# A change to a kernel

A Trainium2 kernel in Tile for eight cores. Each change is traced through the code before it is run; then its result is given, and at the end why.

## The kernel

This version passes the check below.

~~~python
from concourse import mybir
import concourse.bass as bass
BF = mybir.dt.bfloat16
F32 = mybir.dt.float32
ACT = mybir.ActivationFunctionType
ALU = mybir.AluOpType
ENG = mybir.EngineType
CORES = ("core_a", "core_b", "hbm")
def input_shard_spec():
    return {"adj": (CORES, None), "x": (CORES, None), "L0_gnn_h": (CORES, None)}
def kernel(tc, ins, outs):
    nc = tc.nc
    adj, x, h = ins["adj"], ins["x"], ins["L0_gnn_h"]
    out = outs[0]
    def rows(ap):
        return ap.rearrange("(p t) f -> p (t f)", t=8)
    adj_v = adj.rearrange("(m b e) (R q k) -> b R e q m k", m=128, b=4, e=2, R=8, q=4)
    out_v = out.rearrange("(R p t) f -> p R (t f)", R=8, p=128, t=8)
    with (
        tc.sbuf_pool(name="big", bufs=1) as big,
        tc.sbuf_pool(name="land", bufs=5) as land,
        tc.sbuf_pool(name="const", bufs=1) as cp,
        tc.sbuf_pool(name="work", bufs=2) as wp,
        tc.sbuf_pool(name="gates", bufs=1) as gp,
        tc.psum_pool(name="psl1", bufs=1) as psl1,
        tc.psum_pool(name="psl0", bufs=2) as psl0,
        tc.psum_pool(name="psg", bufs=1) as psg,
        tc.psum_pool(name="pst", bufs=2) as pst,
    ):
        T = [big.tile([128, 32, 256], F32, name=f"T{b}") for b in range(4)]
        H0 = [big.tile([128, 8, 256], BF, name=f"H0_{k}") for k in range(4)]
        M1 = [big.tile([128, 8, 128], BF, name=f"M1_{t}") for t in range(8)]
        PIECES = [(0, 2), (2, 2), (4, 2), (6, 1), (7, 1)]
        Y = [H0[t // 2][:, :, (t % 2) * 128 : (t % 2 + n) * 128] for t, n in PIECES]
        xo = cp.tile([128, 8, 128], BF, name="xo")
        x_rows = rows(x)
        for k in range(2):
            nc.sync.dma_start(
                out=xo[:, 4 * k : 4 * k + 4, :].rearrange("p t f -> p (t f)"), in_=x_rows[:, 512 * k : 512 * k + 512]
            )
        ho = cp.tile([128, 8, 128], BF, name="ho")
        h0 = cp.tile([128, 8, 128], BF, name="h0")
        eps = cp.tile([128, 1], F32, name="eps")
        warm = cp.tile([128, 1], F32, name="warm")
        def stats(src, n, tag):
            st = wp.tile([128, n, 6], F32, name=f"st{tag}")
            mv = wp.tile([128, n, 2], F32, name=f"mv{tag}")
            for t in range(n):
                nc.vector.bn_stats(out=st[:, t, :], in_=src[:, t, :])
            for t in range(n):
                nc.vector.bn_aggr(out=mv[:, t, :], in_=st[:, t, :])
            return mv
        with (
            tc.collective(
                replica_groups=[list(range(8))], shared_outs=[t[:] for t in H0 + M1], sems=17
            ) as cc,
            tc.manual_schedule(engines={ENG.PE, ENG.DVE, ENG.Activation, ENG.Pool}),
        ):
            def gather(k, dst, src):
                n = cc.remote_dma_broadcast_einops(dst, src, remote_sem=cc.sems[k], repeat="R p c -> S p R c")
                cc.wait_inc(cc.sems[k], n, acquire=[dst])
            def load(k):
                t, R = divmod(k, 8)
                b, e = divmod(t, 2)
                A = land.tile([128, 4, 256], BF, name="A")
                nc.sync.dma_start(out=A[:], in_=adj_v[b, R, e])
                nc.vector.transpose(
                    out=T[b][:, 4 * R : 4 * R + 4, 128 * e : 128 * e + 128].rearrange("p c (r s) -> p s c r", s=4),
                    in_=A[:].rearrange("p s k -> p (s k)").bitcast(F32).rearrange("p (s r c) -> p s c r", s=4, c=4),
                )
            nc.vector.memset(eps[:], 1e-5)
            nc.vector.memset(warm[:], 1.0)
            nc.scalar.activation(warm[:], warm[:], ACT.Sqrt)
            def ln0_stats(k):
                mv = stats(xo[:, 2 * k : 2 * k + 2, :], 2, f"a{k}")
                sd = wp.tile([128, 2], F32, name=f"sd{k}")
                nc.scalar.activation(sd[:], mv[:, :, 1], ACT.Sqrt, bias=eps[:])
                return mv, sd
            def ln0_apply(k, mv, sd):
                rs = wp.tile([128, 2], F32, name=f"rs{k}")
                nc.vector.reciprocal(out=rs[:], in_=sd[:])
                hk = h0[:, 2 * k : 2 * k + 2, :]
                if k % 2 == 0:
                    for t in range(2):
                        nc.vector.tensor_scalar(
                            out=hk[:, t, :], in0=xo[:, 2 * k + t, :], scalar1=mv[:, t, 0:1], scalar2=rs[:, t : t + 1],
                            op0=ALU.subtract, op1=ALU.mult,
                        )
                    nc.vector.tensor_scalar_max(out=hk, in0=hk, scalar1=0.0)
                else:
                    nn = wp.tile([128, 2], F32, name=f"nn{k}")
                    nc.vector.scalar_tensor_tensor(
                        out=nn[:], in0=mv[:, :, 0], scalar=-1.0, in1=rs[:], op0=ALU.mult, op1=ALU.mult
                    )
                    for t in range(2):
                        nc.scalar.activation(
                            hk[:, t, :], xo[:, 2 * k + t, :], ACT.Relu, bias=nn[:, t : t + 1], scale=rs[:, t : t + 1]
                        )
                gather(k, H0[k][:], hk.rearrange("p t f -> p (t f)"))
            s0, s1 = ln0_stats(0), ln0_stats(1)
            ln0_apply(0, *s0)
            s2 = ln0_stats(2)
            ln0_apply(1, *s1)
            s3 = ln0_stats(3)
            ln0_apply(2, *s2)
            ln0_apply(3, *s3)
            nc.scalar.activation(warm[:], warm[:], ACT.Sigmoid)
            wn = cp.tile([128, 8, 128], BF, name="wn")
            wt = cp.tile([128, 8, 128], BF, name="wt")
            bias = cp.tile([128, 4], F32, name="bias")
            idf = cp.tile([128, 128], F32, name="idf")
            idb = cp.tile([128, 128], BF, name="idb")
            nc.gpsimd.memset(idf[:], 0.0)
            nc.gpsimd.affine_select(
                out=idf[:], in_=idf[:], compare_op=ALU.not_equal, fill=1.0, base=0,
                pattern=[[-1, 128]], channel_multiplier=1,
            )
            nc.gpsimd.memset(wn[:, 7, :], 0.0)
            nc.gpsimd.dma_start(out=ho[:].rearrange("p t f -> p (t f)"), in_=rows(h))
            nc.gpsimd.dma_start(out=wn[:, 0, :], in_=ins["L1_gnn_W_msg"][:, :])
            nc.gpsimd.dma_start(out=wn[:, 1:4, :], in_=ins["L1_gnn_W_ih"].rearrange("(t p) f -> p t f", p=128))
            nc.gpsimd.dma_start(out=wn[:, 4:7, :], in_=ins["L1_gnn_W_hh"].rearrange("(t p) f -> p t f", p=128))
            nc.gpsimd.dma_start(out=wn[0:3, 7, :], in_=ins["L1_gnn_b_ih"].rearrange("(o p) -> o p", o=3))
            nc.gpsimd.dma_start(out=wn[3:6, 7, :], in_=ins["L1_gnn_b_hh"].rearrange("(o p) -> o p", o=3))
            nc.gpsimd.dma_start(out=wn[6:7, 7, :], in_=ins["L1_gnn_b_msg"].rearrange("(o p) -> o p", o=1))
            wmT = wt[:, 0, :]
            wihT = [wt[:, 1 + i, :] for i in range(3)]
            whhT = [wt[:, 4 + i, :] for i in range(3)]
            bcol = cp.tile([128, 7], F32, name="bcol")
            b_r, b_z = bias[:, 0:1], bias[:, 1:2]
            b_in, b_hn, b_msg = bcol[:, 2:3], bcol[:, 5:6], bcol[:, 6:7]
            def weight_transposes():
                for t in range(8):
                    tp = pst.tile([128, 512], F32, name="tp")
                    tpb = tp[:].bitcast(BF)[:, 0:128]
                    nc.tensor.transpose(tpb, wn[:, t, :], idb[:])
                    if t < 7:
                        nc.scalar.copy(out=wt[:, t, :], in_=tpb)
                    else:
                        nc.scalar.copy(out=bcol[:], in_=tpb[:, 0:7])
                nc.gpsimd.tensor_add(out=bias[:, 0:2], in0=bcol[:, 0:2], in1=bcol[:, 3:5])
            base = cp.tile([128, 8, 128], F32, name="base")
            x1 = base
            h1 = cp.tile([128, 8, 128], BF, name="h1")
            h1T = cp.tile([128, 8, 128], BF, name="h1T")
            acc1t = [psl1.tile([128, 512], F32, name=f"acc1_{b}") for b in range(2)]
            acc1 = [acc1t[b % 2][:, (b // 2) * 256 : (b // 2) * 256 + 256] for b in range(4)]
            def adjT(b, R, c, e):
                return T[b][:, 4 * R + c, :].bitcast(BF).rearrange("p (i e)->p i e", e=2)[:, :, e]
            def l0_mm(t, R, acc, js):
                b, e = divmod(t, 2)
                for j in js:
                    nc.tensor.matmul(
                        acc[:, 0:128], lhsT=adjT(b, R, j // 2, j % 2)[:, e * 128 : e * 128 + 128],
                        rhs=H0[j // 2][:, R, (j % 2) * 128 : (j % 2) * 128 + 128],
                        start=(R == 0 and j == 0), stop=(R == 7 and j == 7), skip_group_check=True,
                    )
            mhalf = cp.tile([128, 1], F32, name="mhalf")
            nc.gpsimd.memset(mhalf[:], -0.5)
            def post(t, acc):
                xt = x1[:, t, :]
                nc.vector.scalar_tensor_tensor(
                    out=xt, in0=acc[:, 0:128], scalar=0.9, in1=xt, op0=ALU.mult, op1=ALU.add
                )
                mv = stats(x1[:, t : t + 1, :], 1, "b")
                ve = wp.tile([128, 1], F32, name="ve")
                nc.vector.tensor_scalar_add(out=ve[:], in0=mv[:, 0, 1:2], scalar1=1e-5)
                rp = wp.tile([128, 1], F32, name="rp")
                nc.gpsimd.tensor_tensor(out=rp[:], in0=ve[:], in1=mhalf[:], op=ALU.pow)
                nm = wp.tile([128, 1], F32, name="nm")
                nc.vector.tensor_scalar_mul(out=nm[:], in0=mv[:, 0, 0:1], scalar1=-1.0)
                nn = wp.tile([128, 1], F32, name="nn")
                nc.gpsimd.tensor_mul(out=nn[:], in0=nm[:], in1=rp[:])
                nc.scalar.activation(h1[:, t, :], xt, ACT.Relu, bias=nn[:], scale=rp[:])
            def m_tr(t):
                tp = pst.tile([128, 512], F32, name="tp")
                tpb = tp[:].bitcast(BF)[:, 0:128]
                nc.tensor.transpose(tpb, h1[:, t, :], idb[:])
                nc.scalar.copy(out=h1T[:, t, :], in_=tpb)
            def m_mm(t):
                mp = pst.tile([128, 512], F32, name="tp")
                nc.tensor.matmul(mp[:, 0:128], lhsT=h1T[:, t, :], rhs=wmT, start=True, stop=True)
                m = wp.tile([128, 128], BF, name="m")
                nc.scalar.copy(out=m[:], in_=mp[:, 0:128])
                gather(4 + t, M1[t][:], m[:])
            opened = set()
            def l1_mm(t, b, half, sub=None, last=False):
                c, e = divmod(t, 2)
                lo, hi = (0, 256) if sub is None else (128 * sub, 128 * sub + 128)
                for R in range(4 * half, 4 * half + 4):
                    nc.tensor.matmul(
                        acc1[b][:, lo:hi], lhsT=M1[t][:, R, :], rhs=adjT(b, R, c, e)[:, lo:hi],
                        start=(b % 2 not in opened), stop=(last and R == 4 * half + 3), skip_group_check=True,
                    )
                    opened.add(b % 2)
            def gru_pre(i):
                t, n = PIECES[i]
                w = 128 * n
                if i in (0, 2):
                    ga = psg.tile([128, 512], F32, name="ga")
                    gb = psg.tile([128, 512], F32, name="gb")
                else:
                    ga = psl0.tile([128, 512], F32, name="acc0")
                    gb = psl0.tile([128, 512], F32, name="acc0") if n == 2 else None
                hT = h1T[:, t : t + n, :].rearrange("p t f -> p (t f)")
                if n == 2:
                    g = [ga[:, 0:w], ga[:, w : 2 * w], gb[:, 0:w], gb[:, w : 2 * w]]
                else:
                    g = [ga[:, k * w : k * w + w] for k in range(4)]
                nc.tensor.matmul(g[0], lhsT=whhT[0], rhs=hT, start=True, stop=False, skip_group_check=True)
                nc.tensor.matmul(g[1], lhsT=whhT[1], rhs=hT, start=False, stop=False, skip_group_check=True)
                nc.tensor.matmul(g[3], lhsT=whhT[2], rhs=hT, start=(n == 2), stop=True, skip_group_check=True)
                return g, hT
            def l1_msg(i):
                t, n = PIECES[i]
                w = 128 * n
                msg = wp.tile([128, w], BF, name=f"msg{n}")
                o = 128 * (t % 2)
                nc.scalar.activation(msg[:], acc1[t // 2][:, o : o + w], ACT.Relu, bias=b_msg)
                return msg
            def l1_gates(i, g, hT, msg):
                t, n = PIECES[i]
                for k in (0, 2, 1):
                    nc.tensor.matmul(g[k], lhsT=wihT[k], rhs=msg[:], start=False, stop=True, skip_group_check=True)
                r, z, zc, zh, n2, nn, p1 = [
                    gp.tile([128, 128 * n], dt, name=f"{nm}{n}")
                    for nm, dt in (
                        ("gr", F32), ("gz", F32), ("gzc", F32), ("gzh", BF), ("gn2", F32), ("gnn", F32), ("gp1", BF)
                    )
                ]
                nc.scalar.activation(r[:], g[0], ACT.Sigmoid, bias=b_r)
                nc.vector.scalar_tensor_tensor(out=n2[:], in0=g[3], scalar=b_hn, in1=r[:], op0=ALU.add, op1=ALU.mult)
                nc.scalar.activation(z[:], g[1], ACT.Sigmoid, bias=b_z)
                nc.vector.tensor_add(out=n2[:], in0=n2[:], in1=g[2])
                nc.scalar.activation(nn[:], n2[:], ACT.Tanh, bias=b_in)
                nc.vector.tensor_scalar(out=zc[:], in0=z[:], scalar1=-1.0, scalar2=1.0, op0=ALU.mult, op1=ALU.add)
                nc.vector.tensor_mul(out=zh[:], in0=z[:], in1=hT)
                nc.vector.tensor_mul(out=p1[:], in0=nn[:], in1=zc[:])
                return zh, p1
            def l1_out(i, zh, p1):
                t, n = PIECES[i]
                tp = pst.tile([128, 512], F32, name="tp")
                for k, s in enumerate((zh, p1)):
                    for e in range(n):
                        nc.tensor.matmul(
                            tp[:, e * 128 : e * 128 + 128], lhsT=s[:, e * 128 : e * 128 + 128], rhs=idb[:],
                            start=(k == 0 and e == 0), stop=(k == 1), skip_group_check=True,
                        )
                yb = wp.tile([128, n, 128], BF, name=f"yb{n}")
                nc.vector.tensor_add(
                    out=yb[:], in0=tp[:, 0 : 128 * n].rearrange("p (t f) -> p t f", t=n), in1=x1[:, t : t + n, :]
                )
                gather(12 + i, Y[i], yb[:].rearrange("p t f -> p (t f)"))
                nc.sync.dma_start(out=out_v[:, :, 128 * t : 128 * (t + n)], in_=Y[i])
            ahead = list(range(64))
            def load_to(k):
                while ahead and ahead[0] <= k:
                    load(ahead.pop(0))
            LEAD = 2
            UNIT = 0.53
            units = [(t, b, half) for b in range(4) for t in range(8) for half in range(2)]
            now, ready = 12.0, {}
            def arrive(k):
                return 10.5 + 6.0 + 0.8 * max(0, k - 5) + 0.75 * max(0, k // 8 - 1)
            def fill_unit():
                for u in units:
                    t, b, half = u
                    if t < 7 and ready.get(t, 1e9) <= now and arrive(16 * b + 8 + 4 * half + 3) <= now:
                        units.remove(u)
                        l1_mm(*u)
                        return True
                return False
            load_to(2)
            nc.vector.tensor_copy(out=idb[:], in_=idf[:])
            load_to(4)
            tenth = cp.tile([128, 8, 128], F32, name="tenth")
            nc.gpsimd.tensor_scalar_mul(out=tenth[:], in0=ho[:], scalar1=0.1)
            nc.gpsimd.tensor_add(out=base[:], in0=tenth[:], in1=xo[:])
            accs, pending = {}, []
            def run_pending():
                nonlocal now
                for p in list(pending):
                    if p[0] <= now:
                        pending.remove(p)
                        p[1](*p[2:])
                        now += 0.07
            HEAD = 6
            for t in range(8):
                acc = psl0.tile([128, 512], F32, name="acc0")
                if t == 0:
                    load_to(HEAD)
                    for q in range(4):
                        for R in range(HEAD):
                            l0_mm(0, R, acc, (2 * q, 2 * q + 1))
                            now += 0.14
                    weight_transposes()
                    now = max(now, arrive(HEAD))
                for R in range(8):
                    if t == 0 and R < HEAD:
                        continue
                    k = 8 * t + R
                    load_to(k + LEAD)
                    while now < arrive(k):
                        run_pending()
                        if fill_unit():
                            now += UNIT
                        else:
                            now += 0.1
                    run_pending()
                    l0_mm(t, R, acc, range(8))
                    now += UNIT
                post(t, acc)
                pending.append((now + 2.6, m_tr, t))
                pending.append((now + 3.4, m_mm, t))
                ready[t] = now + 8.5
            while now < ready[7]:
                run_pending()
                if fill_unit():
                    now += UNIT
                else:
                    now += 0.1
            print("left", len(units), now, ready)
            for p in pending:
                p[1](*p[2:])
            rest = [u for u in units if u[0] < 7]
            def l1_rest(b, n=99):
                for u in [u for u in rest if u[1] == b][:n]:
                    l1_mm(*u)
                    rest.remove(u)
            def l1_last(i):
                t, n = PIECES[i]
                l1_rest(t // 2)
                for half in range(2):
                    l1_mm(7, t // 2, half, None if n == 2 else t % 2, half == 1)
                return l1_msg(i)
            msgs, pre, st = {}, {}, {}
            msgs[0] = l1_last(0)
            pre[0] = gru_pre(0)
            l1_rest(3, 3)
            msgs[1] = l1_last(1)
            st[0] = l1_gates(0, *pre[0], msgs[0])
            pre[1] = gru_pre(1)
            l1_rest(3, 3)
            msgs[2] = l1_last(2)
            st[1] = l1_gates(1, *pre[1], msgs[1])
            l1_rest(3)
            l1_out(0, *st[0])
            pre[2] = gru_pre(2)
            msgs[3] = l1_last(3)
            st[2] = l1_gates(2, *pre[2], msgs[2])
            l1_out(1, *st[1])
            pre[3] = gru_pre(3)
            msgs[4] = l1_last(4)
            st[3] = l1_gates(3, *pre[3], msgs[3])
            l1_out(2, *st[2])
            pre[4] = gru_pre(4)
            st[4] = l1_gates(4, *pre[4], msgs[4])
            l1_out(3, *st[3])
            l1_out(4, *st[4])
~~~

## The check

Each version is built for the chip and then run in the instruction-level simulator with its race detector on. The run must end, and the outputs must be finite and agree with the reference within bounds. A version can fail by a data race, a semaphore race, a deadlock, NaN or inf, wrong values, a read of memory that it has not written, or a refusal by the build. The simulator fills memory that was never written with NaN and refuses most reads of bytes that still belong to an earlier tile. Tile gives a tile its slot at its first write; tiles of one tag take their slots in the order in which the code first writes them, while other ready work may be reordered; a deadlock over slots is found when the kernel is built. The race detector takes semaphore waits and drains, with what follows from them, as order. Queue order serves between TensorE's matmuls and transposes, except in the row-tile case below; on another engine it does not order a compute instruction's write after an earlier compute instruction's read, whatever the distance. It also counts as data races, when nothing orders them, two engines on one PSUM bank and 32-partition quadrant, reads included; two matmuls from different row tiles of one tiling mode into one bank and quadrant; and two Pool instructions in which different Q7 cores both read or both write the same 16 partitions, the cores being counted from each operand's start partition. A wait on an engine's compute instruction covers its earlier compute instructions. Most reads of SBUF or PSUM bytes last written under another tensor's name are refused, padding included.

## Change 1, to the kernel above

~~~diff
--- before.py
+++ after.py
@@ -18,7 +18,7 @@
     out_v = out.rearrange("(R p t) f -> p R (t f)", R=8, p=128, t=8)
     with (
         tc.sbuf_pool(name="big", bufs=1) as big,
-        tc.sbuf_pool(name="land", bufs=5) as land,
+        tc.sbuf_pool(name="land", bufs=7) as land,
         tc.sbuf_pool(name="const", bufs=1) as cp,
         tc.sbuf_pool(name="work", bufs=2) as wp,
         tc.sbuf_pool(name="gates", bufs=1) as gp,
@@ -116,21 +116,24 @@
                 pattern=[[-1, 128]], channel_multiplier=1,
             )
             nc.gpsimd.memset(wn[:, 7, :], 0.0)
-            nc.gpsimd.dma_start(out=ho[:].rearrange("p t f -> p (t f)"), in_=rows(h))
-            nc.gpsimd.dma_start(out=wn[:, 0, :], in_=ins["L1_gnn_W_msg"][:, :])
-            nc.gpsimd.dma_start(out=wn[:, 1:4, :], in_=ins["L1_gnn_W_ih"].rearrange("(t p) f -> p t f", p=128))
-            nc.gpsimd.dma_start(out=wn[:, 4:7, :], in_=ins["L1_gnn_W_hh"].rearrange("(t p) f -> p t f", p=128))
-            nc.gpsimd.dma_start(out=wn[0:3, 7, :], in_=ins["L1_gnn_b_ih"].rearrange("(o p) -> o p", o=3))
-            nc.gpsimd.dma_start(out=wn[3:6, 7, :], in_=ins["L1_gnn_b_hh"].rearrange("(o p) -> o p", o=3))
-            nc.gpsimd.dma_start(out=wn[6:7, 7, :], in_=ins["L1_gnn_b_msg"].rearrange("(o p) -> o p", o=1))
+            def side_loads(k):
+                if k == 8:
+                    nc.sync.dma_start(out=ho[:].rearrange("p t f -> p (t f)"), in_=rows(h))
+                    nc.sync.dma_start(out=wn[:, 0, :], in_=ins["L1_gnn_W_msg"][:, :])
+                if k == 24:
+                    nc.sync.dma_start(out=wn[:, 1:4, :], in_=ins["L1_gnn_W_ih"].rearrange("(t p) f -> p t f", p=128))
+                    nc.sync.dma_start(out=wn[:, 4:7, :], in_=ins["L1_gnn_W_hh"].rearrange("(t p) f -> p t f", p=128))
+                    nc.sync.dma_start(out=wn[0:3, 7, :], in_=ins["L1_gnn_b_ih"].rearrange("(o p) -> o p", o=3))
+                    nc.sync.dma_start(out=wn[3:6, 7, :], in_=ins["L1_gnn_b_hh"].rearrange("(o p) -> o p", o=3))
+                    nc.sync.dma_start(out=wn[6:7, 7, :], in_=ins["L1_gnn_b_msg"].rearrange("(o p) -> o p", o=1))
             wmT = wt[:, 0, :]
             wihT = [wt[:, 1 + i, :] for i in range(3)]
             whhT = [wt[:, 4 + i, :] for i in range(3)]
             bcol = cp.tile([128, 7], F32, name="bcol")
             b_r, b_z = bias[:, 0:1], bias[:, 1:2]
             b_in, b_hn, b_msg = bcol[:, 2:3], bcol[:, 5:6], bcol[:, 6:7]
-            def weight_transposes():
-                for t in range(8):
+            def weight_transposes(ts):
+                for t in ts:
                     tp = pst.tile([128, 512], F32, name="tp")
                     tpb = tp[:].bitcast(BF)[:, 0:128]
                     nc.tensor.transpose(tpb, wn[:, t, :], idb[:])
@@ -138,7 +141,8 @@
                         nc.scalar.copy(out=wt[:, t, :], in_=tpb)
                     else:
                         nc.scalar.copy(out=bcol[:], in_=tpb[:, 0:7])
-                nc.gpsimd.tensor_add(out=bias[:, 0:2], in0=bcol[:, 0:2], in1=bcol[:, 3:5])
+                if 7 in ts:
+                    nc.gpsimd.tensor_add(out=bias[:, 0:2], in0=bcol[:, 0:2], in1=bcol[:, 3:5])
             base = cp.tile([128, 8, 128], F32, name="base")
             x1 = base
             h1 = cp.tile([128, 8, 128], BF, name="h1")
@@ -255,13 +259,14 @@
             ahead = list(range(64))
             def load_to(k):
                 while ahead and ahead[0] <= k:
+                    side_loads(ahead[0])
                     load(ahead.pop(0))
-            LEAD = 2
+            LEAD = 4
             UNIT = 0.53
             units = [(t, b, half) for b in range(4) for t in range(8) for half in range(2)]
             now, ready = 12.0, {}
             def arrive(k):
-                return 10.5 + 6.0 + 0.8 * max(0, k - 5) + 0.75 * max(0, k // 8 - 1)
+                return 23.0 + 0.8 * (k - 5) + (k >= 8) * 1.0 + (k >= 24) * 1.2 + 0.73 * max(0, k // 8 - 1)
             def fill_unit():
                 for u in units:
                     t, b, half = u
@@ -273,9 +278,6 @@
             load_to(2)
             nc.vector.tensor_copy(out=idb[:], in_=idf[:])
             load_to(4)
-            tenth = cp.tile([128, 8, 128], F32, name="tenth")
-            nc.gpsimd.tensor_scalar_mul(out=tenth[:], in0=ho[:], scalar1=0.1)
-            nc.gpsimd.tensor_add(out=base[:], in0=tenth[:], in1=xo[:])
             accs, pending = {}, []
             def run_pending():
                 nonlocal now
@@ -293,7 +295,6 @@
                         for R in range(HEAD):
                             l0_mm(0, R, acc, (2 * q, 2 * q + 1))
                             now += 0.14
-                    weight_transposes()
                     now = max(now, arrive(HEAD))
                 for R in range(8):
                     if t == 0 and R < HEAD:
@@ -307,9 +308,17 @@
                         else:
                             now += 0.1
                     run_pending()
+                    if k == 30:
+                        weight_transposes(range(1, 8))
                     l0_mm(t, R, acc, range(8))
                     now += UNIT
+                    if R == 6:
+                        nc.vector.scalar_tensor_tensor(
+                            out=base[:, t, :], in0=ho[:, t, :], scalar=0.1, in1=xo[:, t, :], op0=ALU.mult, op1=ALU.add
+                        )
                 post(t, acc)
+                if t == 0:
+                    pending.append((now + 1.5, weight_transposes, [0]))
                 pending.append((now + 2.6, m_tr, t))
                 pending.append((now + 3.4, m_mm, t))
                 ready[t] = now + 8.5
~~~

### Trace

1. The diff, hunk by hunk.
   - Pool `land`: `bufs` goes from 5 to 7 (tag `A`, bf16 `[128, 4, 256]`).
   - Seven loads into `ho` and `wn` move from `nc.gpsimd` to `nc.sync`, inside `side_loads(k)` at k == 8 and k == 24.
   - `weight_transposes` takes a list `ts`; the `bias` add runs only if 7 is in it.
   - `load_to` calls `side_loads`, `LEAD` goes from 2 to 4, and `arrive` is a new formula.
   - `tenth` and its two Pool instructions go away.
   - `weight_transposes()` leaves the t == 0 head. Blocks 1..7 run at k == 30, and block 0 is pending after t == 0.
   - `base[:, t, :]` is written by one DVE instruction per t at R == 6.

2. Space. One `A` slot is 4*256*2 = 2048 bytes per partition, so two more cost 4096. The removed `tenth` was 8*128*4 = 4096 bytes. The net change is zero. No PSUM pool changes.

3. Is every side load issued before its reader in program order? `load_to(HEAD)` issues up to 6. At k = 6, `load_to(10)` reaches `ahead[0] == 8`, so `ho` and `wn[:, 0, :]` are traced there. The first `ho` read is `if R == 6` at t = 0, which is k = 6, after that call. At k = 20, `load_to(24)` traces the other five loads, and the reader is at k = 30. Both values 8 and 24 are popped exactly once from `range(64)`. Tile therefore sees the writer first and adds the waits.

4. Are these DMAs legal on the sync queue? The Trainium skill's DMA page says that a cast belongs to GpSimd only. `ho` and `wn` are BF. The printed code does not give the dtypes of `h` and the weights. `adj` and `x` already go by `nc.sync` into BF tiles, and the name holds `bf4812`, which points to bf16 inputs throughout. `setup_float32` leaves some doubt, since the old GpSimd route would also have carried a cast. The deciding input lines are left out, so this remains a residual risk.

5. `wn[:, 7, :]`: Pool's memset is traced before the three partial loads at k == 24, so Tile orders memset, then DMA into rows 0:3, 3:6 and 6:7. Rows 7..127 hold zeros. Transposing block 7 reads only written bytes.

6. Does `wmT` exist before `m_mm(0)`? After t = 0 the list gets `(now + 1.5, weight_transposes, [0])`, then `m_tr` at +2.6, then `m_mm` at +3.4. `run_pending` walks the list in insertion order and runs what is due, so block 0 comes first even if all three are due at once. `p[1](*p[2:])` passes `[0]` as `ts`. In this call 7 is absent, so no early `bias` add reads an unwritten `bcol`.

7. The other weights. `range(1, 8)` contains 7, so `bcol` is copied and `bias` added at k = 30 (t = 3, R = 6). `wihT`, `whhT`, `b_msg`, `b_r` and the rest are first used in `gru_pre(0)`, `l1_msg` and `l1_gates`, all after the t loop. k == 30 is certainly met, because the only `continue` needs t == 0. The transposes interrupt the accumulation group of t = 3, but they target `pst` tiles, and `acc` lies in `psl0`. The skill's PSUM page says that a clear reaches only the output's own bank; two live tiles do not share one. The group survives.

8. `base`. Does every row block get its value before `post(t)`? R == 6 occurs for every t; at t = 0, R = 6 equals `HEAD` and is not skipped. `post(t)` follows R = 7. The instruction takes bf16 `ho` and `xo` from SBUF at partition 0 and writes fp32: 0.1*ho + xo, the same sum as before. `post` adds 0.9*acc. `stats` reads only `x1[:, t:t+1, :]`, and `l1_out` reads blocks after their posts. Nothing else names `tenth`. DVE's write then read of `base` is a same-engine RAW, which Tile tracks.

9. Can the new `arrive` make `fill_unit` read a `T` chunk that is not yet loaded? In the t loop it is called only inside `while now < arrive(k)`. A unit needs `arrive(K) <= now < arrive(k)`. `arrive` grows by at least 0.8 per k, with added steps at 8, 24 and each multiple of 8, so K < k, and `load_to(k + 4)` has run. A middle case: unit (0, 0, 1) needs K = 15, so k is at least 16. After the loop all 64 are loaded. M1: `ready[t]` is 8.5 later against 3.4 for `m_mm`, and `run_pending` precedes `fill_unit`, so the gather is traced first.

10. The unit order changes with `now`. Does `start` still hold? `opened` is keyed by `b % 2`, the bank. Only the first matmul in a bank clears; later groups at other columns find clear bits and overwrite. Leftover units go through `rest`, and `l1_last` runs `l1_rest(t // 2)` before reading. Every (t, b, half) with t < 7 is consumed once.

11. Deadlock. PE at k = 30 waits for weight DMAs that are traced between loads 23 and 24; those loads need slots freed by DVE transposes of `A(k-7)`. DVE's program order up to there holds transposes up to load 34 and the `post`s of t ≤ 2, which depend on PE work before k = 30. The `ho` wait on DVE sits after transpose 10, and SP issues `ho` before load 8. Pool's memset of `wn` needs no load. Every dependency listed here points backward in program order, on all eight cores alike, so no cycle arises among them. The gather semaphores keep their indices 0..16 and single use.

12. Removed waits: Pool's add into `base` ordered Pool before DVE; writer and reader are now both DVE. The `tp` tag still has two slots, each written by PE and emptied by ACT before reuse.

13. Weighing: the riskiest new accesses are the moved loads. The `load_to(k + LEAD)` call ahead of the readers closes their order, and the pending order closes `wmT`. Only the unseen weight dtype remains open. A pass is the forecast.

Verdict before the run: it passes the check (chance of passing: 84 in 100).

### Result

The version passed the check.

## Why change 1 passed

A near version read memory that it had not written, or went out of bounds:

~~~text
concourse.bass_interp.WorkerFailure: Worker process crashed during simulation: 1 (exit code 1), 2 (exit code 1), 3 (exit code 1), 4 (exit code 1), 5 (exit code 1), 6 (exit code 1), 7 (exit code 1), 8 (exit code 1)
Worker 1 raised RuntimeError: Attempt to read data for sbuf tensor wt_216 (id: 46) accessed memory that's uninitialized
(The other workers' errors are in this exception's `raised`, and on stderr.)
~~~

From that version to this one:

~~~diff
--- before.py
+++ after.py
@@ -309,6 +309,4 @@
                             now += 0.1
                     run_pending()
-                    if k == 12:
-                        weight_transposes([0])
                     if k == 30:
                         weight_transposes(range(1, 8))
@@ -320,4 +318,6 @@
                         )
                 post(t, acc)
+                if t == 0:
+                    pending.append((now + 1.5, weight_transposes, [0]))
                 pending.append((now + 2.6, m_tr, t))
                 pending.append((now + 3.4, m_mm, t))
~~~

The easiest place to break was the first read of `wt[:, 0, :]`, as `rhs=wmT` in `m_mm(0)`. The change removed the head's `weight_transposes()`, which had filled `wt` before any `m_mm` was queued.

What keeps it right is `pending.append((now + 1.5, weight_transposes, [0]))`, placed ahead of the entries for `m_tr` and `m_mm`. `run_pending` walks the list in that order and compares due times. Block 0 is due at +1.5 and `m_mm` at +3.4, so the writer is always traced first.

The near version wrote block 0 at `if k == 12`. Counted by hand, `now` is about 25.16 after t = 0, so `m_mm` is due at about 28.56. `arrive(11)` is 28.8, so the `run_pending` calls at k = 11 already trace `m_mm(0)`, before k = 12 arrives. It then read `wt` with no writer ahead of it. The message names `wt_216` as "uninitialized"; it does not name the reader, but only `m_mm` reads block 0, `m_mm(1)` is queued after k = 12, and the other blocks are read only after k = 30, so the reader was `m_mm(0)`.

The deciding rule is the check's: most reads of never-written memory are refused, a matmul's `rhs` among them. The order itself comes from the code.

The trace in hindsight. The forecast was right. Step 6 decided it: the list order and the smaller due time put block 0 before `m_mm`.

Step 12 is false in "each written by PE and emptied by ACT before reuse": the `tp` tile in `l1_out` is read by `nc.vector.tensor_add`, so DVE empties it; Tile orders that reuse too.

Step 9's bound `now < arrive(k)` is not exact: `run_pending` runs between that test and `fill_unit` and adds 0.07 for each entry it runs, so K < k does not strictly follow. The conclusion stands, because the few entries due at once add far less than the 0.8 between arrivals, so K is at most k, and `load_to(k + LEAD)` has already traced that load.

Step 4 rested on input dtypes that are not printed. The result settles for the build and simulator that the moved loads are accepted on `nc.sync`, but says nothing about the chip. Step 11's deadlock question is likewise settled for the build and the simulator.

To carry over. When a setup step moves from a fixed place into a loop driven by a modelled clock, compute when its first reader is queued to run and check that the writer is traced earlier, by list order and due time.
